# A change to a kernel

A Trainium2 kernel in raw Bass. Each change is traced through the code before it is run; then its result is given, and at the end why.

## The inputs

From the reference program:

~~~python
kernel_name = 'mk_pixart_resid_d2_seqx_r4_76b3ec'
~~~

The reference program's inputs, by name, type and shape:

~~~text
x: float32 [1, 2048, 256]
ctx_1024: float32 [1, 1601, 256]
condB_tau: float32 [1]
fside_BxS2_0: float32 [1, 1601]
condB_pt: float32 [1]
_lenS2: int32 [1]
L0_xcond_Wq: float32 [256, 256]
L0_xcond_bq: float32 [256]
L0_xcond_Wk: float32 [256, 256]
L0_xcond_bk: float32 [256]
L0_xcond_Wv: float32 [256, 256]
L0_xcond_bv: float32 [256]
L0_xcond_Wo: float32 [256, 256]
L0_xcond_bo: float32 [256]
L0_ffn_router_w: float32 [8, 256]
L0_ffn_router_b: float32 [8]
L0_ffn_expert_w: float32 [8, 256, 256]
L0_ffn_expert_b: float32 [8, 256]
L1_xcond_W_a: float32 [256, 256]
L1_xcond_W_c: float32 [256, 512]
L1_ffn_slot_init: float32 [64, 256]
L1_ffn_w1: float32 [512, 128]
L1_ffn_b1: float32 [128]
L1_ffn_w2: float32 [128, 64]
L1_ffn_b2: float32 [64]
L1_ffn_tau: float32 [1]
L1_ffn_Wih: float32 [768, 256]
L1_ffn_Whh: float32 [768, 256]
L1_ffn_bih: float32 [768]
L1_ffn_bhh: float32 [768]
L1_ffn_wq: float32 [256, 64]
L1_ffn_bq: float32 [64]
L1_ffn_wk: float32 [256, 64]
L1_ffn_bk: float32 [64]
L1_ffn_wv: float32 [256, 256]
L1_ffn_bv: float32 [256]
L1_ffn_ln_g: float32 [256]
L1_ffn_ln_b: float32 [256]
L1_ffn_wvp: float32 [256, 256]
L1_ffn_bvp: float32 [256]
L1_ffn_wo: float32 [256, 256]
L1_ffn_bo: float32 [256]
~~~

## The kernel

This version passes the check below. Parts that the changes do not touch are left out, as marked.

~~~python
from contextlib import ExitStack
import concourse.bass as bass
from concourse import mybir
F32 = mybir.dt.float32
BF16 = mybir.dt.bfloat16
I32 = mybir.dt.int32
ALU = mybir.AluOpType
ACT = mybir.ActivationFunctionType
AX = mybir.AxisListType
P = 128
T, D = 2048, 256
S = 1601
H, E = 16, 16
KT = D // P
CT = 512
NC = T // CT
TT = CT // P
HG = 4
# ... lines 19 to 24 left out
NS, TOPK = 64, 8
DQ, DH = 64, 128
# ... lines 27 to 32 left out
RING = 3
# ... lines 34 to 36 left out
K_PARTS = len(PART_OF_ROW)
# ... lines 38 to 99 left out
JOBS += [("gb0", f"e{NE - 1}", 4, 4), ("gb1", "gb0", 2, 4), ("t2a", "gb1", 11, 3), ("t2b", "t2a", 2, 3),
         ("score0", "t2b", 3, 3), ("score1", "score0", 2, 3), ("aTa", "score1", 13, 3), ("aTb", "aTa", 2, 3),
         ("z0", "aTb", 3, 9), ("z1", "z0", 8, 9), ("t3a", "z1", 20, 3), ("t3b", "t3a", 2, 3), ("h", "t3b", 3, 5),
         ("logits", "h", 6, 2), ("slots", "logits", 14, 6), ("alphaT", "slots", 4, 3)]
def places():
    fixed = sorted([(q, q + 3) for q in O_AT] + [(q, q + 2) for q in M_AT])
    ring, at = [(0, 0), (0, 0)], {}
    for name, after, lag, hold in JOBS:
# ... lines 108 to 115 left out
        at[name] = q
# ... lines 117 to 119 left out
def job_numbers():
    order = [("m", 0)]
    for c in range(NC):
# ... lines 123 to 129 left out
        if c == 0:
            first = len(order)
# ... lines 132 to 134 left out
    numbers = {job: (0, i) for i, job in enumerate(order[:first])}
    numbers.update({job: (1 - i % 2, i // 2 + (first if i % 2 else 0)) for i, job in enumerate(order[first:])})
# ... lines 137 to 143 left out
HALF_JOBS = (["ot", "y", "t1", "router", "e0", "e1", "gateT"] + [f"e{i}" for i in range(2, NE // 2)]
             + ["gb", "t2", "score", "aT", "z", "t3", "h", "logits", "slots", "alphaT"])
HALF_JOB = {name: divmod(i, 2)[::-1] for i, name in enumerate(HALF_JOBS)}
HALF_BANKS = ((RING, 0), (RING + 1, 1))
# ... lines 148 to 153 stand in the diff
    with ExitStack() as ctx:
        def sb(name, shape, dt=F32):
            return ctx.enter_context(nc.sbuf_tensor(name, shape, dt))
        def ps(name, shape, dt=F32):
# ... lines 158 to 160 left out
        q_parts = nc.dram_tensor("q_parts", (3, D, T), BF16, kind="Internal").ap()
        d_parts = nc.dram_tensor("d_parts", (3, ST * P), BF16, kind="Internal").ap()
        x3_dram = nc.dram_tensor("x3", (T, D), F32, kind="Internal").ap().rearrange("(a p) d -> p a d", p=P)
        x_dram = io["x"].rearrange("(a p) d -> p a d", p=P)
# ... lines 165 to 167 left out
        qst = sb("q_stack", [P, NG, HG, CT], BF16)
        v_sb = sb("v_heads", [P, ST, H, 32])
        probs_raw = sb("probs", [P, 2 * HG * CT])
# ... lines 171 to 175 left out
        attc_raw = sb("attn_chunk", [P, NG * CT])
        att = attc_raw[:, 0:2 * CT].rearrange("p (t d) -> p t d", t=TT)
        attT = attc_raw[:, 2 * CT:4 * CT].rearrange("p (k n) -> p k n", k=KT)
        o_raw = sb("o_unnormed", [P, CT])
# ... lines 180 to 186 stand in the diff
                  for places in ([(kst_raw, 3 * HG * S // 2 + a * (S + 1) // 2) for a in range(3)],
                                 [(alphaT_raw, 0), (alphaT_raw, (S + 1) // 2), (attc_raw, 0)])]
        q_part = [raw[:, at:at + 3 * CT // 2].bitcast(BF16).rearrange("p (a t) -> p a t", a=3)
                  for raw, at in ((probs_raw, KT * S), (kst_raw, 3 * HG * S // 2 + 3 * (S + 1) // 2))]
        xb = sb("xb", [P, TT, D])
        xn = sb("xn", [P, TT, D + 1])
        xnT = sb("xnT", [P, KT, CT])
        work = sb("work", [P, TT, W])
        work2 = sb("work2", [P, TT, W])
        hT = sb("hT", [P, CT])
        q32 = work[:].rearrange("p t w -> p (t w)").rearrange("p (m n) -> p m n", m=2)
        rest = work2[:].rearrange("p t w -> p (t w)").rearrange("p (m n) -> p m n", m=2)
        ident = sb("ident", [P, P])
# ... lines 200 to 209 left out
        wa = attc_flat[:, 3 * CT:3 * CT + KT * D].rearrange("p (k n) -> p k n", k=KT)
# ... lines 211 to 253 left out
        lg, lgr, elg, alpha = (work[:].rearrange("p t w -> p (t w)")[:, TT * NS * i:TT * NS * (i + 1)]
# ... lines 255 to 257 left out
        at = [0]
        def late(n_rows, *shape):
            n = 1
            for x in shape:
                n *= x
            a = kst_raw[0:n_rows, at[0]:at[0] + n]
            at[0] += n
            assert at[0] <= H * S // 2
            if len(shape) == 2:
                a = a.rearrange("p (a b) -> p a b", a=shape[0])
            return a
# ... lines 269 to 275 stand in the diff
        b_qk = late(DQ, 2)
        rz, gate_n, hid_n, s_new, comm, y_ln = late(NS, 2 * D), late(NS, D), late(NS, D), late(NS, D), late(NS, D), late(NS, D)
        vec = late(NS, D)
        sT = late(P, KT, NS)
# ... lines 280 to 286 stand in the diff
        ps_m = ps("ps_m", [P, RING + 2, CT])
        ps_o = ps("ps_o", [P, CT])
        ps_x = ps_m[:, RING + 1, :]
        names = """ld_const ld_early ld_cond ld_encwin ld_expert ld_delta delta_stored ld_delta_k ld_ones ld_fill ld_k ld_slot
# ... lines 291 to 299 left out
            p_gh p_wvo p_wvo_sb p_t p_tb
            p_si p_siT_ps p_siT p_gi p_rz p_sig p_npre p_n p_snew p_snT_ps p_snT p_qkv p_qkT p_lg
            p_nmax p_exp p_attn p_attT_ps p_attT p_comm p_var p_rstd p_y p_yT_ps p_yT
            p_svo p_svo_sb out_psum out_ready out_stored""".split()
# ... lines 304 to 314 left out
        def bank(job, c):
            return ps_m[:, RING + JOB[job, c][0], :]
# ... lines 317 to 324 left out
        def taken(ins, job, c):
            ins.then_inc(bank_taken[JOB[job, c][0]], 1)
# ... lines 327 to 333 left out
        def half_bank(job, h):
            return ps_m[:, HALF_BANKS[h][HALF_JOB[job][0]], :]
# ... lines 336 to 343 left out
        def takes_half(ins, job, h):
            ins.then_inc(half_taken[h][HALF_JOB[job][0]], 1)
# ... lines 346 to 350 left out
        def tiles(h):
            return slice(HT * h, HT * h + HT)
        def cols(h):
            return slice(HC * h, HC * h + HC)
        def of_half(h, i):
            return work[:, tiles(h), :].rearrange("p t w -> p (t w)")[:, HT * NS * i:HT * NS * (i + 1)]\
                .rearrange("p (t n) -> p t n", t=HT)
        block = ctx.enter_context(nc.Block())
        const_loads = [
            (iota_w[:], io["c_iota"].partition_broadcast(P)), (rank[:], io["c_rank"].partition_broadcast(P)),
            (wc[:], io["L1_W_cT"].rearrange("(k p) n -> p k n", p=P)),
            (w1[:], io["w1"].rearrange("(k p) n -> p k n", p=P)),
            (w2[:], io["w2"]),
            (rw[:], io["router_wT"].rearrange("(k p) n -> p k n", p=P)),
            (rb[:], io["router_b"].partition_broadcast(P)),
            (bo0[:], io["L0_bo"].partition_broadcast(P)),
            (b2[:], io["b2"].partition_broadcast(P)),
            (b1[:], io["b1"].rearrange("(p a) -> p a", a=1)),
            (slotT[:], io["slot_initT"].rearrange("(k p) n -> p k n", p=P)),
            (wa, io["L1_W_aT"].rearrange("(k p) n -> p k n", p=P)),
            (wo_rows[:], io["L0_WoT"].rearrange("(k p) n -> p k n", p=P)),
        ]
        eb_loads = [(eb[NX * t:NX * t + NX, t, :], io["expert_b"]) for t in range(TT)]
        slot_loads = [
            (wihT, io["WihT"].rearrange("(k p) n -> p k n", p=P)), (whhT, io["WhhT"].rearrange("(k p) n -> p k n", p=P)),
            (wqs, io["wq"].rearrange("(k p) n -> p k n", p=P)), (wks, io["wk"].rearrange("(k p) n -> p k n", p=P)),
            (wvs, io["wv"].rearrange("(k p) n -> p k n", p=P)), (wvps, io["wvp"].rearrange("(k p) n -> p k n", p=P)),
# ... lines 378 to 384 stand in the diff
        N_FILL = 16 * len(eb_loads)
        k_cols = [(i * CT, min(CT, S - i * CT)) for i in range((S + CT - 1) // CT)]
        N_BLOCKS = len(BLOCKS)
        def part(b, a):
# ... lines 389 to 392 left out
        def v_psum(i):
            return ps_m[0:rows_of(i), i % RING, 0:D] if i < V_EARLY else ps_o[0:rows_of(i), 0:D]
        def block_cols(b):
            return k_cols[BLOCKS[b][1]][1] if BLOCKS[b][0] == "K" else CT
        def k_loads(g):
            return K_PARTS + (g == 3)
        def move_k(eng, g, rows, done, first_col=0, end_col=S):
            m, first = g * HG // (P // E), g * HG % (P // E)
            for j in rows:
                eng.dma_start(kst[16 * j:16 * j + 16, HG * g:HG * g + HG, first_col:end_col],
                              k_part[m][PART_OF_ROW[j]][E * first:E * (first + HG), first_col:end_col]).then_inc(done, 16)
        def move_q(eng, g, rows):
            m, first = g * HG // (P // E), g * HG % (P // E)
            for j in rows:
                part = [a for start, a, copies in PART_GROUPS for _ in range(copies)][j]
                eng.dma_start(qst[16 * j:16 * j + 16, g, :, :], q_part[m][E * first:E * (first + HG), part, :])\
# ... lines 409 to 412 left out
        def load_q(eng, g, chunk):
            for j, part, n in PART_GROUPS:
                for i in range(n):
                    src = q_parts[part, HG * E * g:HG * E * (g + 1), chunk * CT:chunk * CT + CT]
# ... lines 417 to 419 left out
        def _(sp):
            def load_w(i, name):
                sp.dma_start(wqkv[:, i], io[name].rearrange("(k p) n -> p k n", p=P)).then_inc(w_loaded[i], 16)
            def load_ctx(i):
                at_col, n = k_cols[i]
                sp.dma_start(ctxT[:, :, at_col:at_col + n],
                             io["ctxT"].rearrange("(k p) s -> p k s", p=P)[:, :, at_col:at_col + n])\
# ... lines 427 to 439 left out
            sp.dma_start(qst[DELTA_ROW:DELTA_ROW + 3, :, :, :].rearrange("p g h t -> p g (h t)"),
                         ones_sb[0:3, :].unsqueeze(1).broadcast_to((3, NG, HG * CT))).then_inc(s["ld_ones"], 16)
# ... lines 442 to 450 left out
            rows = range(K_PARTS)
# ... lines 452 to 473 left out
            move_k(sp, 2, rows, k_loaded[2])
# ... lines 475 to 483 left out
            move_k(sp, 3, rows, k_loaded[3])
# ... lines 485 to 489 left out
            for k in range(KT):
                sp.dma_start(expert_w[:, k, :], io["expert_wT"][k]).then_inc(s["ld_expert"], 16)
# ... lines 492 to 509 left out
            sp.wait_ge(s["qk_ready"], HG * SLOTS * NC)
            for dst, src in slot_loads:
                sp.dma_start(dst, src).then_inc(s["ld_slot"], 16)
            store_x3(NC - 1)
# ... lines 514 to 526 stand in the diff
            pool.memset(eps[:], 1e-5)
            pool.memset(neg_big[:], -BIG)
            pool.memset(ones_sb, 1.0).then_inc(s["consts_set"], 1)
            pool.memset(xn[:, :, D:D + 1], 1.0)
# ... lines 531 to 563 left out
            pool.dma_start(enc_win[:], io["ctxT"].rearrange("(k p) s -> p k s", p=P)[:, :, bass.ds(w0, W)])\
# ... lines 565 to 598 left out
        def _(act):
            act.dma_start(delta_a[:], io["fside"]).then_inc(s["ld_delta"], 16)
            act.dma_start(cond[:], io["cond"]).then_inc(s["ld_cond"], 16)
            act.dma_start(win_i[:, 0:1], io["lenS2"].partition_broadcast(P)).then_inc(s["ld_cond"], 16)
            act.dma_start(ident[:], io["c_ident"]).then_inc(s["ld_early"], 16)
# ... lines 604 to 618 left out
            def block_mid(b):
                act.wait_ge(s["blk_rest"], b + 1)
                act.copy(part(b, 1), rest[:, b % 2, 0:block_cols(b)]).then_inc(s["blk_mid"], 1)
            def take_v(st):
# ... lines 623 to 626 left out
                act.copy(v_sb[0:n, st, :, 0:E], v_psum(st).rearrange("p (h e) -> p h e", h=H)).then_inc(s["v_taken"], 1)
            def step(kind, *args):
# ... lines 629 to 651 left out
                if kind == "N":
# ... lines 653 to 655 left out
                    for t in range(TT):
                        last = act.activation(xn[:, t, 0:D], (xa, xb)[i % 2][:, t, :], ACT.Identity, bias=off[:, t:t + 1],
                                              scale=rstd[:, t:t + 1])
                    last.then_inc(s["xn_ready"], 1)
                if kind == "T":
                    act.wait_ge(s["xnT_psum"], args[0] + 1)
                    act.copy(xnT[:], ps_m[:, RING:RING + 2, :]).then_inc(s["xnT_ready"], 1)
# ... lines 663 to 665 left out
                if kind == "X":
                    act.wait_ge(s["win_psum"], 2)
                    act.copy(win_v[:], ps_o[:].rearrange("p (k w) -> p k w", k=KT)).then_inc(s["win_copied"], 1)
# ... lines 669 to 677 left out
            def take_o(c, g):
# ... lines 679 to 681 left out
                act.copy(o_raw[:], ps_o[:]).then_inc(s["o_taken"], 1)
# ... lines 683 to 685 left out
            def behind(c):
# ... lines 687 to 699 left out
                taken(act.copy(gateT[:], bank("gateT", c)[0:TT * NX, 0:P]), "gateT", c)
# ... lines 701 to 707 left out
                for t in range(TT):
                    if t == 2:
                        yield AT["score1"] + 6
                    last = act.activation(work2[:, t, :], work[:, t, :], ACT.Exp, bias=st4[:, 0, t:t + 1],
                                          accum_out=rowsum[:, t:t + 1])
                last.then_inc(s["rowsum_ready"], 1)
# ... lines 714 to 717 left out
                for i in range(2):
                    yield AT[f"z{i}"] + 8
                    wait_filled(act, f"z{i}", c)
                    taken(act.activation(work[:, 2 * i:2 * i + 2, :].rearrange("p a w -> p (a w)"),
                                         bank(f"z{i}", c), ACT.Tanh), f"z{i}", c)
# ... lines 723 to 728 left out
                taken(act.activation(hT[:], bank("h", c), ACT.Gelu, bias=hbias[:, 0:1]), "h", c)
                yield AT["logits"] + 8
                act.wait_ge(s["lg_ready"], c + 1)
                for t in range(TT):
                    last = act.activation(elg[:, t, :], lg[:, t, :], ACT.Exp, bias=st4[:, 1, t:t + 1])
# ... lines 734 to 740 stand in the diff
                    g, st = k // ST, k % ST
                    if st == 1 and (g or c):
                        take_o(c, g - 1)
# ... lines 744 to 751 left out
            def take_turned(name, h, dst):
                wait_half_filled(act, name, h)
                takes_half(act.copy(dst[:, :, cols(h)], half_bank(name, h).rearrange("p (k n) -> p k n", k=KT)), name, h)
# ... lines 755 to 757 left out
            def take_gates(h):
                wait_half_filled(act, "gateT", h)
                takes_half(act.copy(gateT[0:HT * NX, :], half_bank("gateT", h)[0:HT * NX, 0:P]), "gateT", h)
            def window_exp(h):
                act.wait_ge(s["negmax_ready"], NC + h)
                act.activation(tail[:, tiles(h)], st4[:, 0, tiles(h)], ACT.Exp, bias=neg_big[:, 0:1])
                for t in range(HT * h, HT * h + HT):
                    last = act.activation(work2[:, t, :], work[:, t, :], ACT.Exp, bias=st4[:, 0, t:t + 1],
                                          accum_out=rowsum[:, t:t + 1])
                last.then_inc(s["rowsum_ready"], 1)
            def window_tanh(h):
                wait_half_filled(act, "z", h)
                takes_half(act.activation(work[:, tiles(h), :].rearrange("p a w -> p (a w)"), half_bank("z", h), ACT.Tanh), "z", h)
            def gelu(h):
                wait_half_filled(act, "h", h)
                takes_half(act.activation(hT[:, cols(h)], half_bank("h", h)[:, 0:HC], ACT.Gelu, bias=hbias[:, 0:1]), "h", h)
            def slot_exp(h):
                act.wait_ge(s["lg_ready"], NC + h)
                for t in range(HT):
                    last = act.activation(of_half(h, 2)[:, t, :], of_half(h, 0)[:, t, :], ACT.Exp,
                                          bias=st4[:, 1, HT * h + t:HT * h + t + 1])
# ... lines 779 to 786 stand in the diff
            router_exp(0)
            take_turned("t1", 1, xnT)
            take_gates(0)
            router_exp(1)
# ... lines 791 to 806 left out
            for k in range(KT):
                last = act.activation(wvo[:, k, :], ps_o[:, D * k:D * k + D], ACT.Identity, scale=slot_cols[:, 0, k:k + 1])
            last.then_inc(s["p_wvo_sb"], 1)
# ... lines 810 to 816 left out
            act.activation(att_s, ps_x[0:NS, 0:NS], ACT.Exp, bias=small[:, 2:3], scale=DQ ** -0.5,
                           accum_out=small[:, 3:4]).then_inc(s["p_exp"], 1)
        @block.tensor
        def _(pe):
            def project(b):
                kind, i, m = BLOCKS[b]
                at_col, n = k_cols[i] if kind == "K" else (0, CT)
# ... lines 824 to 946 left out
            def turn_o(n):
                pe.wait_ge(s["o_taken"], n + 1)
                bank_free(pe, "o", n)
                for t in range(TT):
                    mm = pe.transpose(bank("o", n)[:, P * t:P * t + P], o_raw[:, P * t:P * t + P], ident[:])
                filled(mm, "o", n)
            def product(out, lhsT, rhs, first=True, last=True):
                for k in range(KT):
                    mm = pe.matmul(out, lhsT[:, k, :], rhs[:, k, :], start=(first and k == 0), stop=(last and k == KT - 1))
                return mm
            def keep_warm(n, out):
                for _ in range(n):
                    pe.matmul(out, ident[:], wc[:, 0:KT, :], start=True, stop=True)
            def slot_gates():
                pe.wait_ge(s["ld_slot"], 16 * len(slot_loads))
                product(ps_e[0][0:NS, :], slotT, whhT[:, :, 0:2 * D], last=False)
                product(ps_e[1][0:NS, 0:D], slotT, whhT[:, :, 2 * D:3 * D]).then_inc(s["p_gh"], 1)
            def slot_output():
                pe.wait_ge(s["ld_slot"], 16 * len(slot_loads))
                for k in range(KT):
                    mm = product(ps_o[:, D * k:D * k + D], wvpT[:, :, P * k:P * k + P], wos)
                mm.then_inc(s["p_wvo"], 1)
            def slot_columns():
                pe.wait_ge(s["ld_slot"], 16 * len(slot_loads))
                for m in range(KT):
                    mm = product(ps_e[1][:, D + m:D + m + 1], wvps[:, :, P * m:P * m + P], slot_cols[:, 1, :].unsqueeze(2))
# ... lines 973 to 979 stand in the diff
                    if t == 2:
                        yield AT[name] + 1
                    mm = pe.transpose(bank(name, c)[:, P * t:P * t + P], src[:, t, P * k:P * k + P], ident[:])
                filled(mm, name, c)
            def rows_by(name, c, tiles, rows, weights):
                bank_free(pe, name, c)
                for i, t in enumerate(tiles):
                    if i:
                        yield AT[name] + i
                    for k in range(KT):
                        mm = pe.matmul(bank(name, c)[:, D * i:D * i + D], rows[:, k, P * t:P * t + P], weights[:, k, :],
                                       start=(k == 0), stop=(k == KT - 1))
                filled(mm, name, c)
            def behind(c):
# ... lines 994 to 1016 left out
                for t in range(TT):
                    for k in range(KT):
                        mm = pe.matmul(bank("router", c)[:, NX * t:NX * t + NX], xnT[:, k, P * t:P * t + P],
# ... lines 1020 to 1061 left out
                for i in range(2):
# ... lines 1063 to 1067 left out
                    for t in range(2):
                        tok = P * (2 * i + t)
                        o = bank(name, c)[:, D * t:D * t + D]
                        for k in range(KT):
                            yield AT[name] + 4 * t + k
                            pe.matmul(o, aT[:, k, tok:tok + P], win_v[:, k, :], start=(k == 0), stop=False)
                        for k in range(KT):
                            yield AT[name] + 4 * t + 2 + k
                            mm = pe.matmul(o, xnT[:, k, tok:tok + P], wc[:, KT + k, :], start=False, stop=(k == KT - 1))
# ... lines 1077 to 1086 left out
                for half in range(2):
                    at = slice(half * CT // 2, half * CT // 2 + CT // 2)
                    for k in range(KT):
                        yield AT["h"] + 2 * half + k
                        mm = pe.matmul(bank("h", c)[:, at], w1[:, k, :], xnT[:, k, at], start=(k == 0), stop=(k == KT - 1))
# ... lines 1092 to 1095 left out
                for t in range(TT):
                    mm = pe.matmul(bank("logits", c)[:, NS * t:NS * t + NS], hT[:, P * t:P * t + P], w2[:],
# ... lines 1098 to 1102 left out
                for t in range(TT):
                    yield AT["slots"] + t
                    mm = pe.matmul(bank("slots", c)[0:NS, 0:D + 1], alpha[:, t, :], xn[:, t, :],
                                   start=(t == 0), stop=(t == TT - 1))
# ... lines 1107 to 1114 stand in the diff
                for k in range(SLOTS):
                    g, st = k // ST, k % ST
                    n = rows_of(st)
                    if st == 0:
# ... lines 1119 to 1138 left out
            def turned_half(name, h, src):
                half_free(pe, name, h)
                for k in range(KT):
                    for t in range(HT):
                        mm = pe.transpose(half_bank(name, h)[:, HC * k + P * t:HC * k + P * t + P],
                                          src[:, HT * h + t, P * k:P * k + P], ident[:])
# ... lines 1145 to 1148 left out
            def rows_half(name, h, after, rows, weights):
                wait_half_taken(pe, after, h)
                half_free(pe, name, h)
                for t in range(HT):
                    for k in range(KT):
                        mm = pe.matmul(half_bank(name, h)[:, D * t:D * t + D], rows[:, k, HC * h + P * t:HC * h + P * t + P],
# ... lines 1155 to 1164 left out
            def expert_half(i, h):
                half_free(pe, f"e{i}", h)
                tok, j = HC * h + P * (i // 4), i % 4
# ... lines 1168 to 1171 left out
            def gates_half(h):
                pe.wait_ge(s["gate_ready"], NC + h)
                half_free(pe, "gateT", h)
                fills_half(pe.transpose(half_bank("gateT", h)[0:HT * NX, 0:P], hot8[:, tiles(h), :].rearrange("p t e -> p (t e)"),
                                        ident[:]), "gateT", h)
            def bias_half(h):
                wait_half_taken(pe, "gateT", h)
                half_free(pe, "gb", h)
                for t in range(HT):
                    mm = pe.matmul(half_bank("gb", h)[:, D * t:D * t + D], gateT[0:HT * NX, :], eb[0:HT * NX, t, :],
                                   start=True, stop=True)
                fills_half(mm, "gb", h)
            def window_half(h):
                half_free(pe, "z", h)
                for t in range(HT):
                    tok = HC * h + P * t
                    o = half_bank("z", h)[:, D * t:D * t + D]
                    for k in range(KT):
                        pe.matmul(o, xnT[:, k, tok:tok + P], wc[:, KT + k, :], start=(k == 0), stop=False)
                    if t == 0:
                        wait_half_taken(pe, "aT", h)
                    for k in range(KT):
                        mm = pe.matmul(o, attT[:, k, tok:tok + P], win_v[:, k, :], start=False, stop=(k == KT - 1))
                fills_half(mm, "z", h)
            def hidden_half(h):
                wait_half_taken(pe, "t3", h)
                half_free(pe, "h", h)
                for k in range(KT):
                    mm = pe.matmul(half_bank("h", h)[:, 0:HC], w1[:, k, :], xnT[:, k, cols(h)], start=(k == 0), stop=(k == KT - 1))
                fills_half(mm, "h", h)
            def logits_half(h):
                wait_half_taken(pe, "h", h)
                half_free(pe, "logits", h)
                for t in range(HT):
                    mm = pe.matmul(half_bank("logits", h)[:, NS * t:NS * t + NS], hT[:, HC * h + P * t:HC * h + P * t + P], w2[:],
                                   start=True, stop=True)
                fills_half(mm, "logits", h)
            def slots_half(h):
                pe.wait_ge(s["alpha_ready"], NC + h)
                half_free(pe, "slots", h)
                for t in range(HT):
                    mm = pe.matmul(half_bank("slots", h)[0:NS, 0:D + 1], of_half(h, 3)[:, t, :], xn[:, HT * h + t, :],
                                   start=(t == 0), stop=(t == HT - 1))
# ... lines 1215 to 1222 stand in the diff
            pe.wait_ge(s["max_taken"], UNITS * NG * NC)
            turned_half("ot", 0, att)
            turned_half("ot", 1, att)
# ... lines 1226 to 1275 left out
            for name in ("slots", "alphaT"):
                wait_half_taken(pe, name, 1)
            def transpose_slots(src, ready, done):
                pe.wait_ge(s[ready], 1)
                for k in range(KT):
                    mm = pe.transpose(ps_x[:, NS * k:NS * k + NS], src[:, P * k:P * k + P], ident[0:NS, 0:NS])
                mm.then_inc(s[done], 1)
            keep_warm(2, ps_m[:, 0, :])
            transpose_slots(vec, "p_si", "p_siT_ps")
            pe.wait_ge(s["p_siT"], 1)
            product(ps_e[0][0:NS, :], sT, wihT[:, :, 0:2 * D], first=False)
            product(ps_m[0:NS, 1, 0:D], sT, wihT[:, :, 2 * D:3 * D]).then_inc(s["p_gi"], 1)
            keep_warm(4, ps_m[:, 0, :])
            transpose_slots(s_new, "p_snew", "p_snT_ps")
            pe.wait_ge(s["p_snT"], 1)
            product(ps_e[0][0:DQ, 0:NS], wqs, sT)
            product(ps_e[1][0:DQ, 0:NS], wks, sT)
            product(ps_m[0:NS, 3, 0:D], sT, wvs).then_inc(s["p_qkv"], 1)
            pe.wait_ge(s["p_qkT"], 1)
            pe.matmul(ps_x[0:NS, 0:NS], qkT[:, 0, :], qkT[:, 1, :], start=True, stop=True).then_inc(s["p_lg"], 1)
            keep_warm(1, ps_m[:, 0, :])
            pe.wait_ge(s["p_attn"], 1)
            pe.transpose(ps_x[0:NS, P:P + NS], att_s, ident[0:NS, 0:NS]).then_inc(s["p_attT_ps"], 1)
            pe.wait_ge(s["p_attT"], 1)
            pe.matmul(ps_m[0:NS, 3, 0:D], att_sT, comm, start=True, stop=True).then_inc(s["p_comm"], 1)
            keep_warm(4, ps_m[:, 0, :])
# ... lines 1302 to 1316 stand in the diff
            def split(b):
                kind, i, m = BLOCKS[b]
                n = block_cols(b)
                dve.wait_ge(s["blk_hi"], b + 1)
# ... lines 1321 to 1353 left out
            def masks():
# ... lines 1355 to 1357 left out
                dve.tensor_copy(bv_rows, bv_cols.unsqueeze(2).broadcast_to((P, KT, P)))
# ... lines 1359 to 1368 left out
            def stats(src):
# ... lines 1370 to 1373 left out
                for t in range(TT):
                    last = dve.bn_aggr(mv[:, t, :], bst[:, t, :])
                last.then_inc(s["var_ready"], 1)
            def normal(src, n):
                dve.wait_ge(s["rstd_ready"], n)
                for t in range(TT):
                    last = dve.tensor_scalar(xn[:, t, 0:D], src[:, t, :], mv[:, t, 0:1], rstd[:, t:t + 1],
                                             ALU.subtract, ALU.mult)
                last.then_inc(s["xn_ready"], 1)
# ... lines 1383 to 1398 left out
            def step(kind, *args):
# ... lines 1400 to 1415 left out
                if kind == "u":
                    dve.wait_ge(s["hb_psum"], 1)
                    dve.tensor_tensor(hbias[:], ps_x[:, 0:1], b1[:], ALU.add)
                    dve.tensor_tensor(bo0[:], bo0[:], ps_x[:, W:W + D], ALU.add).then_inc(s["hb_ready"], 1)
                if kind == "w":
                    dve.wait_ge(s["win_psum"], 1)
                    dve.tensor_tensor(win_k[:], ps_x[:].rearrange("p (k w) -> p k w", k=KT),
                                      keep[:].unsqueeze(1).broadcast_to((P, KT, W)), ALU.mult).then_inc(s["win_masked"], 1)
# ... lines 1424 to 1451 left out
            def spread_stats(src, at):
# ... lines 1453 to 1459 left out
                for t in range(TT):
                    last = dve.bn_aggr(mv[:, t, :], bst[:, t, :])
                last.then_inc(s["var_ready"], 1)
            def behind(c):
# ... lines 1464 to 1500 left out
                for i in range(NE):
                    t, j = i // 4, i % 4
                    for e in (2 * j, 2 * j + 1):
# ... lines 1504 to 1507 left out
                        last = dve.scalar_tensor_tensor(out=xb[:, t, :], in0=bank(f"e{i}", c)[:, D * (e % 2):D * (e % 2) + D],
# ... lines 1509 to 1535 left out
                for t in range(TT):
                    if t == 2:
                        yield AT["score1"] + 9
                    last = dve.tensor_scalar(work[:, t, :], work2[:, t, :], st4[:, 6, t:t + 1], None, ALU.mult)
                last.then_inc(s["a_ready"], 1)
# ... lines 1541 to 1611 left out
            def stats_half(src, h):
# ... lines 1613 to 1616 left out
                for t in range(HT * h, HT * h + HT):
                    last = dve.bn_aggr(mv[:, t, :], bst[:, t, :])
                last.then_inc(s["var_ready"], 1)
            def normal_half(src, i, h):
                dve.wait_ge(s["rstd_ready"], norm_no(i, h))
                for t in range(HT * h, HT * h + HT):
                    last = dve.tensor_scalar(xn[:, t, 0:D], src[:, t, :], mv[:, t, 0:1], rstd[:, t:t + 1], ALU.subtract, ALU.mult)
                last.then_inc(s["xn_ready"], 1)
# ... lines 1625 to 1654 left out
            def take_expert(i, h):
                t, j = HT * h + i // 4, i % 4
                for e in (2 * j, 2 * j + 1):
# ... lines 1658 to 1660 left out
                    last = dve.scalar_tensor_tensor(out=xb[:, t, :], in0=half_bank(f"e{i}", h)[:, D * (e % 2):D * (e % 2) + D],
# ... lines 1662 to 1672 left out
            def window_weights(h):
# ... lines 1674 to 1680 left out
                for t in range(HT * h, HT * h + HT):
                    last = dve.tensor_scalar(work[:, t, :], work2[:, t, :], st4[:, 6, t:t + 1], None, ALU.mult)
                last.then_inc(s["a_ready"], 1)
# ... lines 1684 to 1762 left out
            window_scores(1)
            normal_half(xres, 2, 0)
            window_max(1)
# ... lines 1766 to 1772 stand in the diff
            third_sum(1).then_inc(s["x3_ready"], 1)
            stats_half(xres, 1)
            add_slots(0)
            normal_half(xres, 2, 1)
# ... lines 1777 to 1783 stand in the diff
            dve.tensor_scalar(small[:, 0:1], slot_acc[:, D:D + 1], 1e-8, None, ALU.add)
            dve.drain()
            dve.reciprocal(small[:, 1:2], small[:, 0:1])
            dve.drain()
            dve.tensor_scalar(vec, slot_acc[:, 0:D], small[:, 1:2], None, ALU.mult).then_inc(s["p_si"], 1)
            def copy_T(ready, done):
                dve.wait_ge(s[ready], 1)
                dve.tensor_copy(sT, ps_x[:, 0:KT * NS].rearrange("p (k n) -> p k n", k=KT)).then_inc(s[done], 1)
            copy_T("p_siT_ps", "p_siT")
            dve.wait_ge(s["p_gi"], 1)
            dve.tensor_tensor(rz, ps_e[0][0:NS, :], b_ih[:, 0:2 * D], ALU.add).then_inc(s["p_rz"], 1)
            dve.tensor_tensor(gate_n, ps_m[0:NS, 1, 0:D], b_ih[:, 2 * D:3 * D], ALU.add)
# ... lines 1796 to 1801 left out
            dve.tensor_tensor(s_new, slot0, gate_n, ALU.subtract)
# ... lines 1803 to 1806 left out
            copy_T("p_snT_ps", "p_snT")
            dve.wait_ge(s["p_qkv"], 1)
            for i in range(2):
                dve.tensor_scalar(qkT[:, i, :], ps_e[i][0:DQ, 0:NS], b_qk[:, i:i + 1], None, ALU.add)
            dve.tensor_tensor(comm, ps_m[0:NS, 3, 0:D], b_v, ALU.add).then_inc(s["p_qkT"], 1)
            dve.wait_ge(s["p_lg"], 1)
            dve.tensor_reduce(small[:, 4:5], ps_x[0:NS, 0:NS], AX.X, ALU.max)
# ... lines 1814 to 1820 left out
            dve.tensor_copy(att_sT, ps_x[0:NS, P:P + NS]).then_inc(s["p_attT"], 1)
            dve.wait_ge(s["p_comm"], 1)
            dve.tensor_tensor(y_ln, s_new, ps_m[0:NS, 3, 0:D], ALU.add)
            dve.drain()
            dve.bn_stats(bst[0:NS, 0, :], y_ln)
            dve.drain()
# ... lines 1827 to 1840 stand in the diff
    from concourse import mybir as _mybir
    from concourse.bass_utils import run_bass_kernel_spmd
    x = {k: np.asarray(v) for k, v in inputs.items()}
    def by_rows(a):
        return a.reshape(NG, HG, E, -1).transpose(0, 2, 1, 3).reshape(a.shape)
    arrays = {
        "x": x["x"][0], "ctxT": x["ctx_1024"][0].T, "fside": np.pad(x["fside_BxS2_0"][0], (0, ST * P - S)).reshape(ST, P),
        "lenS2": x["_lenS2"],
        "cond": np.concatenate([by_rows(x["L0_xcond_bq"]).reshape(KT, P).T, by_rows(x["L0_xcond_bk"]).reshape(KT, P).T]
                               + [np.broadcast_to(x[name], (P, 1)) for name in ("condB_tau", "condB_pt", "L1_ffn_tau")]
                               + [x["L0_xcond_bv"].reshape(KT, P).T], axis=1),
        "L0_WqT": by_rows(x["L0_xcond_Wq"]).T, "L0_WkT": by_rows(x["L0_xcond_Wk"]).T, "L0_WvT": x["L0_xcond_Wv"].T,
        "L0_WoT": x["L0_xcond_Wo"].T,
        "L0_bo": x["L0_xcond_bo"],
        "router_wT": x["L0_ffn_router_w"].T, "router_b": x["L0_ffn_router_b"],
        "expert_wT": x["L0_ffn_expert_w"].transpose(2, 0, 1).reshape(KT, P, NX * D), "expert_b": x["L0_ffn_expert_b"],
        "L1_W_aT": x["L1_xcond_W_a"].T, "L1_W_cT": x["L1_xcond_W_c"].T,
        "slot_init": x["L1_ffn_slot_init"], "slot_initT": x["L1_ffn_slot_init"].T,
        "w1": x["L1_ffn_w1"], "b1": x["L1_ffn_b1"], "w2": x["L1_ffn_w2"], "b2": x["L1_ffn_b2"],
        "WihT": x["L1_ffn_Wih"].T, "WhhT": x["L1_ffn_Whh"].T,
        "bih": x["L1_ffn_bih"], "bhh": x["L1_ffn_bhh"], "wq": x["L1_ffn_wq"], "bq": x["L1_ffn_bq"],
        "wk": x["L1_ffn_wk"], "bk": x["L1_ffn_bk"], "wv": x["L1_ffn_wv"], "bv": x["L1_ffn_bv"],
        "wvp": x["L1_ffn_wvp"], "wvpT": x["L1_ffn_wvp"].T,
        "slot_cols": np.stack([x[f"L1_ffn_{name}"].reshape(KT, P).T for name in ("ln_g", "ln_b", "bvp")], axis=1),
        "wo": x["L1_ffn_wo"], "L1_bo": x["L1_ffn_bo"],
# ... lines 1866 to 1870 left out
    io = {k: nc.dram_tensor(f"in_{k}", a.shape, _mybir.dt.from_np(a.dtype), kind="ExternalInput").ap() for k, a in arrays.items()}
    io["out"] = nc.dram_tensor("out_0", (T, D), _mybir.dt.float32, kind="ExternalOutput").ap()
    build(nc, io)
    r = run_bass_kernel_spmd(nc, [{f"in_{k}": a for k, a in arrays.items()}], core_ids=[0])
    return r.results[0]["out_0"].reshape(1, T, D)
~~~

## The check

Each version is built for the chip and then run in the instruction-level simulator with its race detector on. The run must end, and the outputs must be finite and agree with the reference within bounds. A version can fail by a data race, a semaphore race, a deadlock, NaN or inf, wrong values, a read of memory that it has not written, or a refusal by the build. The simulator fills memory that was never written with NaN and refuses most reads of bytes that still belong to an earlier tile.

## Change 1, to the kernel above

~~~diff
--- before.py
+++ after.py
@@ -148,6 +148,8 @@
 HT = TT // 2
 HC = CT // 2
 NORMS = NC + 3 * (NC - 1)
+def out_bank(c, i):
+    return (0, RING)[(c + (c == NC - 1 and i)) % 2]
 def rows_of(st):
     return LAST if st == ST - 1 else P
 def build(nc, io):
@@ -180,7 +182,7 @@
         scratch = sb("scratch", [P, CT])
         wo_rows = sb("wo_rows", [P, KT, D])
         alphaT_raw = sb("alphaT", [P, T])
-        alphaT = alphaT_raw[0:NS + 1, :]
+        alphaT = alphaT_raw[:, 0:T // 2]
         xa = sb("xa", [P, TT, D])
         attc_flat = attc_raw[:]
         k_part = [[raw[:, at:at + (S + 1) // 2].bitcast(BF16) for raw, at in places]
@@ -269,7 +271,7 @@
         wihT, whhT = late(P, KT, 3 * D), late(P, KT, 3 * D)
         wqs, wks = late(P, KT, DQ), late(P, KT, DQ)
         wvs, wvps, wos = late(P, KT, D), late(P, KT, D), late(P, KT, D)
-        wvpT, wvo, tb = late(P, KT, D), late(P, KT, D), late(P, KT, NS)
+        wvpT, wvo, tb = late(P, KT, D), late(P, KT, D), late(P, KT, P)
         slot_cols, t_col = late(P, 3, KT), late(P, KT)
         b_ih, b_hh = late(NS, 3 * D), late(NS, 3 * D)
         b_v, slot0 = (late(NS, D) for _ in range(2))
@@ -280,7 +282,8 @@
         qkT = late(DQ, 2, NS)
         att_s = late(NS, NS)
         att_sT = late(NS, NS)
-        svo = late(NS + 1, D)
+        yT = late(P, KT, P)
+        svo, bo_rows = late(P, D), late(P, D)
         small = late(NS, 16)
         x_end = probs_raw[:].rearrange("p (a d) -> p a d", d=D)
         ps_e = [ps(f"ps_e{i}", [P, CT]) for i in range(2)]
@@ -378,7 +381,7 @@
             (wos, io["wo"].rearrange("(k p) n -> p k n", p=P)),
             (wvpT, io["wvpT"].rearrange("(k p) n -> p k n", p=P)), (slot_cols, io["slot_cols"]),
             (b_ih, io["bih"].partition_broadcast(NS)), (b_hh, io["bhh"].partition_broadcast(NS)),
-            (b_v, io["bv"].partition_broadcast(NS)), (slot0, io["slot_init"]), (svo[NS:NS + 1, :], io["L1_bo"].unsqueeze(0)), (b_qk[:, 0:1], io["bq"].rearrange("(p a) -> p a", a=1)),
+            (b_v, io["bv"].partition_broadcast(NS)), (slot0, io["slot_init"]), (bo_rows, io["L1_bo"].partition_broadcast(P)), (b_qk[:, 0:1], io["bq"].rearrange("(p a) -> p a", a=1)),
             (b_qk[:, 1:2], io["bk"].rearrange("(p a) -> p a", a=1)),
         ]
         N_CONST = 16 * len(const_loads)
@@ -514,13 +517,18 @@
             sp.wait_ge(s["x3_stored"], 16 * NC)
             sp.dma_start(x_end, x3_dram).then_inc(s["x_end_loaded"], 16)
             out = io["out"].rearrange("(a p) d -> p a d", p=P)
-            for c in range(NC):
+            def store_out(first, end):
+                sp.dma_start(out[:, first:end, :], x_end[:, first:end, :]).then_inc(s["out_stored"], 16)
+            for c in range(NC - 1):
                 sp.wait_ge(s["out_ready"], c + 1)
-                sp.dma_start(out[:, TT * c:TT * c + TT, :], x_end[:, TT * c:TT * c + TT, :]).then_inc(s["out_stored"], 16)
+                store_out(TT * c, TT * c + TT)
+            for i in range(HT):
+                sp.wait_ge(s["out_ready"], NC + i)
+                store_out(TT * (NC - 1) + 2 * i, TT * (NC - 1) + 2 * i + 2)
             for g in range(NG):
                 sp.wait_ge(q_loaded[g], 96 * NC)
                 sp.wait_ge(m_loaded[g], 32 * NC)
-            sp.wait_ge(s["out_stored"], 16 * NC)
+            sp.wait_ge(s["out_stored"], 16 * (NC + HT - 1))
         @block.gpsimd
         def _(pool):
             pool.memset(neg_half[:], -0.5)
@@ -734,7 +742,7 @@
                 last.then_inc(s["elg_ready"], 1)
                 yield AT["alphaT"] + 2
                 wait_filled(act, "alphaT", c)
-                taken(act.copy(alphaT[0:NS, c * CT:c * CT + CT], bank("alphaT", c)[0:NS, :]), "alphaT", c)
+                taken(act.copy(alphaT[:, c * HC:c * HC + HC], bank("alphaT", c)[:, 0:HC]), "alphaT", c)
             def chunk(c):
                 work = begin(behind(c - 1)) if c else None
                 for k in range(SLOTS):
@@ -779,8 +787,8 @@
                 last.then_inc(s["elg_ready"], 1)
             def take_alphaT(h):
                 wait_half_filled(act, "alphaT", h)
-                at = CT * (NC - 1) + HC * h
-                takes_half(act.copy(alphaT[0:NS, at:at + HC], half_bank("alphaT", h)[0:NS, 0:HC]), "alphaT", h)
+                at = HC * (NC - 1) + P * h
+                takes_half(act.copy(alphaT[:, at:at + P], half_bank("alphaT", h)[:, 0:P]), "alphaT", h)
             take_turned("ot", 0, attT)
             take_turned("ot", 1, attT)
             take_turned("t1", 0, xnT)
@@ -973,7 +981,7 @@
                 mm.then_inc(s["p_t"], 1)
             def slot_bias():
                 pe.wait_ge(s["p_tb"], 1)
-                product(ps_m[0:NS, 2, 0:D], tb, wos, last=False)
+                product(ps_m[:, 2, 0:D], tb, wos, last=False)
             def turned(name, c, src, k):
                 bank_free(pe, name, c)
                 for t in range(TT):
@@ -1107,8 +1115,9 @@
                 filled(mm, "slots", c)
                 yield AT["alphaT"]
                 bank_free(pe, "alphaT", c)
-                for t in range(TT):
-                    mm = pe.transpose(bank("alphaT", c)[0:NS, P * t:P * t + P], alpha[:, t, :], ident[:])
+                for t in range(0, TT, 2):
+                    mm = pe.transpose(bank("alphaT", c)[:, HT * NS * t // 2:HT * NS * t // 2 + P],
+                                      alpha[:, t:t + 2, :].rearrange("p t n -> p (t n)"), ident[:])
                 filled(mm, "alphaT", c)
             def chunk(c):
                 work = begin(behind(c - 1)) if c else None
@@ -1215,8 +1224,7 @@
                 fills_half(mm, "slots", h)
             def alphaT_half(h):
                 half_free(pe, "alphaT", h)
-                for t in range(HT):
-                    mm = pe.transpose(half_bank("alphaT", h)[0:NS, P * t:P * t + P], of_half(h, 3)[:, t, :], ident[:])
+                mm = pe.transpose(half_bank("alphaT", h)[:, 0:P], of_half(h, 3).rearrange("p t n -> p (t n)"), ident[:])
                 fills_half(mm, "alphaT", h)
             for b in range(2):
                 pe.wait_ge(bank_taken[b], 1 + max(n for bank_no, n in JOB.values() if bank_no == b))
@@ -1302,15 +1310,22 @@
             transpose_slots(y_ln, "p_y", "p_yT_ps")
             pe.wait_ge(s["p_yT"], 1)
             pe.wait_ge(s["p_wvo_sb"], 1)
-            product(ps_m[0:NS, 2, 0:D], sT, wvo, first=False).then_inc(s["p_svo"], 1)
+            product(ps_m[:, 2, 0:D], yT, wvo, first=False).then_inc(s["p_svo"], 1)
             keep_warm(1, ps_m[:, 0, :])
             pe.wait_ge(s["p_svo_sb"], 1)
             for c in range(NC):
                 if c >= 2:
                     pe.wait_ge(s["out_ready"], c - 1)
-                for t in range(TT):
-                    mm = pe.matmul(ps_m[:, 2 * (c % 2) + t // 2, D * (t % 2):D * (t % 2) + D],
-                                   alphaT[:, CT * c + P * t:CT * c + P * t + P], svo, start=True, stop=True)
+                for i in range(HT):
+                    at = HC * c + P * i
+                    if c == NC - 1 and i:
+                        pe.wait_ge(s["out_ready"], NC - 1)
+                    for j in range(2):
+                        rows = slice(NS * j, NS * j + NS)
+                        mm = pe.matmul(ps_m[:, out_bank(c, i) + j, D * i:D * i + D], alphaT[rows, at:at + P], svo[rows, :],
+                                       start=True, stop=True)
+                    if c == NC - 1 and i == 0:
+                        mm.then_inc(s["out_psum"], 1)
                 mm.then_inc(s["out_psum"], 1)
         @block.vector
         def _(dve):
@@ -1766,7 +1781,7 @@
             dve.wait_ge(s["p_t"], 1)
             dve.tensor_tensor(t_col, ps_e[1][:, D:D + KT], slot_cols[:, 2, :], ALU.add)
             dve.drain()
-            dve.tensor_copy(tb, t_col.unsqueeze(2).broadcast_to((P, KT, NS))).then_inc(s["p_tb"], 1)
+            dve.tensor_copy(tb, t_col.unsqueeze(2).broadcast_to((P, KT, P))).then_inc(s["p_tb"], 1)
             window_weights(1)
             slot_top(0)
             slot_weights(0)
@@ -1777,7 +1792,6 @@
             dve.tensor_tensor(b_ih[:, 0:2 * D], b_ih[:, 0:2 * D], b_hh[:, 0:2 * D], ALU.add)
             dve.wait_ge(s["p_gh"], 1)
             dve.tensor_tensor(hid_n, ps_e[1][0:NS, 0:D], b_hh[:, 2 * D:3 * D], ALU.add)
-            dve.memset(alphaT_raw[NS:NS + 1, :], 1.0)
             slot_top(1)
             slot_weights(1)
             add_slots(1)
@@ -1827,14 +1841,27 @@
             dve.bn_aggr(small[:, 7:9], bst[0:NS, 0, :]).then_inc(s["p_var"], 1)
             dve.wait_ge(s["p_rstd"], 1)
             dve.tensor_scalar(y_ln, y_ln, small[:, 7:8], small[:, 10:11], ALU.subtract, ALU.mult).then_inc(s["p_y"], 1)
-            copy_T("p_yT_ps", "p_yT")
+            dve.wait_ge(s["p_yT_ps"], 1)
+            for k in range(KT):
+                copy = dve.tensor_copy(yT[:, k, :].rearrange("p (a n) -> p a n", a=2),
+                                       ps_x[:, NS * k:NS * k + NS].unsqueeze(1).broadcast_to((P, 2, NS)))
+            copy.then_inc(s["p_yT"], 1)
             dve.wait_ge(s["p_svo"], 1)
-            dve.tensor_copy(svo[0:NS, :], ps_m[0:NS, 2, 0:D]).then_inc(s["p_svo_sb"], 1)
+            dve.tensor_tensor(svo, ps_m[:, 2, 0:D], bo_rows, ALU.add).then_inc(s["p_svo_sb"], 1)
             dve.wait_ge(s["x_end_loaded"], 16)
-            for c in range(NC):
+            def add_output(c, pairs):
+                n = len(pairs)
+                tok = x_end[:, TT * c + 2 * pairs[0]:TT * c + 2 * pairs[0] + 2 * n, :].rearrange("p (i j) d -> p j i d", j=2)
+                first = out_bank(c, pairs[0])
+                out = ps_m[:, first:first + 2, D * pairs[0]:D * pairs[0] + D * n]\
+                    .rearrange("p j (i d) -> p j i d", d=D)
+                dve.tensor_tensor(tok, tok, out, ALU.add).then_inc(s["out_ready"], 1)
+            for c in range(NC - 1):
                 dve.wait_ge(s["out_psum"], c + 1)
-                tok = x_end[:, TT * c:TT * c + TT, :].rearrange("p (b a) d -> p b (a d)", b=2)
-                dve.tensor_tensor(tok, tok, ps_m[:, 2 * (c % 2):2 * (c % 2) + 2, :], ALU.add).then_inc(s["out_ready"], 1)
+                add_output(c, (0, 1))
+            for i in range(HT):
+                dve.wait_ge(s["out_psum"], NC + i)
+                add_output(NC - 1, (i,))
 def kernel(**inputs):
     import numpy as np
     import concourse.bacc as bacc
~~~

### Trace

1. Hunks in order.
- `out_bank(c, i)`: bank 0 or 3 (`RING`).
- `alphaT` becomes [128, 1024].
- `tb` becomes [128, KT, 128].
- New `yT`, `bo_rows`; `svo` is [128, 256].
- `L1_bo` loads into `bo_rows`; the length of `slot_loads` is unchanged.
- SP: five stores, final wait `16 * (NC + HT - 1)`.
- ACT: two narrower `alphaT` copies on 128 partitions.
- PE: `slot_bias` on 128 partitions; paired transposes in `behind` and `alphaT_half`; `p_svo` product from `yT`; output matmuls by row tile.
- DVE: wider `tb`; ones-row memset removed; `yT` copies; `svo` add; `add_output`.

Constants: NC=4, TT=4, HT=2, HC=256, NS=64, KT=2.

2. Does `late` still fit under `H * S // 2` = 12808 floats? wihT+whhT 3072; wqs+wks 256 (3328); wvs, wvps, wos 1536 (4864); wvpT, wvo, tb 512+512+256 (6144); slot_cols, t_col 8 (6152); b_ih, b_hh 1536 (7688); b_v, slot0 512 (8200); b_qk 2 (8202); rz 512 plus five of 256 (9994); vec 256 (10250); sT 128 (10378); qkT, att_s, att_sT 256 (10634); yT 256, svo 256, bo_rows 256 (11402); small 16 (11418). That is 45672 of 51232 bytes; lines 269 to 286 are all visible, so the assert holds. `bo_rows` is loaded behind `sp.wait_ge(s["qk_ready"], HG * SLOTS * NC)`, the wait that ends the use of `kst`.

3. Layout of `alphaT`. In `behind`, t=0 writes bank columns 2·64·0//2 = 0..128 and t=2 writes 256//2 = 128..256. The input `alpha[:, t:t+2, :]` is a contiguous [128, 128]; after the transpose, tile t lies on partitions 0-63 and tile t+1 on 64-127. ACT copies `[:, 0:HC]`, all written, to columns 256c. For the last chunk `at = 768 + 128h`: 768..896 and 896..1024, from one transpose of `of_half(h, 3)`, [128, 2·64]. PE reads `alphaT[rows, at:at + P]` with `at = HC * c + P * i`: c=0,i=1 gives 128; c=3,i=1 gives 896. Pair i, rows j is token tile 2i+j. All 1024 columns on all 128 partitions are written by ACT. `filled`, `taken`, `fills_half`, `takes_half` still occur once per job, and PE passes `wait_half_taken(pe, name, 1)` for "alphaT" before the tail.

New writes reach partitions 64-127 of `alphaT_raw`, which `k_part[1]` aliases. The first copy comes in `behind(0)`, during chunk 1, and the same columns on partitions 0-63 were overwritten at that point. `move_k` for g=2 and g=3 reads both partition halves; PE consumes all four groups in chunk 0, with the `k_loaded` waits in left-out lines.

4. Does moving the bias change values? Before, the ones row added `L1_bo` once per token. Now each token receives Σ alpha·(svo + bo), which equals the old result when the alpha row sums to 1. `alpha` is formed from `elg` (Exp of shifted logits); the normalising lines are left out. The printed names `slot_top` and `slot_weights` fit a normalised top-k softmax, and nothing printed shows another sum. The memset carried no wait or increment.

5. Bank 2 accumulation. `slot_bias` has `start` at k=0 and now writes 128 partitions; `tb` is fully written by the broadcast copy before `p_tb`. The second `product(..., yT, wvo, first=False)` adds on the same 128 partitions and columns 0:256. The Trainium skill, "PSUM — Partial Sum Buffer", says a first matmul clears the written bits over the whole bank on the quadrants it writes. Is another first matmul issued in bank 2 on partitions 64-127 in between? `HALF_BANKS = ((3, 0), (4, 1))` uses banks 3, 0, 4, 1; `keep_warm` in the tail uses bank 0; the slot products use banks 1, 3, 4. Bank 2 stays untouched in the printed lines. The call site of `slot_bias` is left out.

6. `yT`. `transpose_slots(y_ln, ...)` writes `ps_x[:, 0:128]` on 128 partitions. After `p_yT_ps`, k=0 copies columns 0..64 twice into `yT[:, 0, :]`, k=1 columns 64..128. One PSUM input each, disjoint outputs, increment on the second copy of a FIFO queue. Duplicated columns give rows 64-127 equal to rows 0-63 of the product.

7. `svo` add: one PSUM input, one SBUF input, both from partition 0. Is the DMA into `bo_rows` ordered before this read? PE waits `ld_slot >= 16 * len(slot_loads)` in `slot_gates`, later increments `p_svo`, and DVE waits `p_svo`. The chain covers all loads.

8. Output matmuls. Operands `alphaT[rows]` and `svo[rows]` both start at partition 0 (j=0) or 64 (j=1), K=64, M=128, N=256, output at partition 0. The Trainium skill, "TensorE: Matmul & The Clock Gate", requires the tile row to match the operands' start partition, among 0/32/64/96; 64 qualifies. Different row tiles of one tiling mode must not write one bank and quadrant unordered: j=0 uses `out_bank`, j=1 the next bank.
- c=0: banks 0,1 for i=0 and 1. c=1: banks 3,4. c=2: banks 0,1.
- c=3: i=0 gives (3+0)%2=1, banks 3,4; i=1 gives (3+True)%2=0, banks 0,1, columns 256:512.

Banks 0 and 3 take only row tile 0, banks 1 and 4 only row tile 64 in this loop. Earlier full-height writes (`keep_warm(1)` into bank 0) precede the `p_svo` wait chain in PE order, and matmuls complete in program order. Every matmul has `start=True`, so the second column half clears bits only, and data remains.

9. Earlier readers of those banks. Bank 1 (`gate_n`), bank 3 (`y_ln` add), bank 4 (`yT` copies) are read by DVE before the add that increments `p_svo_sb`, which PE awaits.

10. Bank reuse against `out_ready`. c=2 waits ≥1: the add of c=0 on banks 0,1 is finished. c=3 waits ≥2: the add of c=1 on banks 3,4 is finished. c=3,i=1 waits ≥3: the add of c=2 on banks 0,1 is finished. While DVE reads 3,4 for the fourth add, PE writes 0,1.

11. Counts. `out_psum`: 1, 2, 3, then 4 after i=0, then 5. At i=0 of c=3 the `mm` gets one increment; the trailing one lands on the `mm` of i=1, j=1. DVE waits 1, 2, 3, `NC + 0` = 4, 5. `out_ready` reaches 5; SP waits 1, 2, 3, 4, 5. Stores cover tiles 0:4, 4:8, 8:12, 12:14, 14:16; five times 16 = 80 = 16·(4+2−1). Each semaphore has one incrementing engine, and the `out_stored` wait takes the full total. No cycle: PE's wait for 3 needs `out_psum` 3, already issued.

12. `add_output` shapes. c=1, pairs (0,1): `tok` is tiles 4:8 as [p, j, i, d], tile 2i+j; `out` is banks 3:5, columns 0:512 as [p, j, i, d]. c=3, pairs (1,): tiles 14:16, banks 0:2, columns 256:512. Three free dimensions, one PSUM input, in place on identical patterns, mapping as in step 3. The fifth add writes tiles 14:16 while the store reads 12:14.

13. No step reached a failure. The riskiest new accesses are the partition-64 matmuls, kept apart by `out_bank(c, i) + j`, and the reuse of banks 0,1 in the last chunk, closed by `pe.wait_ge(s["out_ready"], NC - 1)`. The remaining doubt is the alpha row sum of step 4. The forecast is a pass.

Verdict before the run: it passes the check (chance of passing: 77 in 100).

### Result

The version passed the check. It also gave the right result on a Trainium2 chip.

## Why change 1 passed

A near version failed with a data race:

~~~text
PsumBankConflict: PSUM bank conflict (core 0): DVE READ(ps_m) and the earlier PE WRITE(ps_m) both use PSUM bank 5, partitions 0-31, and nothing orders them: the earlier instruction is PE instruction #3478 and engine DVE is only synchronized with PE instructions through #3477.
Prior Instruction I-8867 :  PE Matmult out=[dt.float32@ps_m_set+1792:[[2560, 128], [1, 256]]] in=[dt.float32@k_stack_set+10890:[[12816, 64], [1, 256]], dt.float32@alphaT_set+896:[[2048, 64], [1, 128]]] start_tensor_calc=True stop_tensor_calc=True tile_size=(64, 128) tile_position=(0, 0) 
[cut]
~~~

From that version to this one:

~~~diff
--- before.py
+++ after.py
@@ -149,5 +149,6 @@
 HC = CT // 2
 NORMS = NC + 3 * (NC - 1)
-OUT_BANKS = (0, RING)
+def out_bank(c, i):
+    return (0, RING)[(c + (c == NC - 1 and i)) % 2]
 def rows_of(st):
     return LAST if st == ST - 1 else P
@@ -1318,7 +1319,9 @@
                 for i in range(HT):
                     at = HC * c + P * i
+                    if c == NC - 1 and i:
+                        pe.wait_ge(s["out_ready"], NC - 1)
                     for j in range(2):
                         rows = slice(NS * j, NS * j + NS)
-                        mm = pe.matmul(ps_m[:, OUT_BANKS[c % 2] + j, D * i:D * i + D], alphaT[rows, at:at + P], svo[rows, :],
+                        mm = pe.matmul(ps_m[:, out_bank(c, i) + j, D * i:D * i + D], alphaT[rows, at:at + P], svo[rows, :],
                                        start=True, stop=True)
                     if c == NC - 1 and i == 0:
@@ -1850,5 +1853,6 @@
                 n = len(pairs)
                 tok = x_end[:, TT * c + 2 * pairs[0]:TT * c + 2 * pairs[0] + 2 * n, :].rearrange("p (i j) d -> p j i d", j=2)
-                out = ps_m[:, OUT_BANKS[c % 2]:OUT_BANKS[c % 2] + 2, D * pairs[0]:D * pairs[0] + D * n]\
+                first = out_bank(c, pairs[0])
+                out = ps_m[:, first:first + 2, D * pairs[0]:D * pairs[0] + D * n]\
                     .rearrange("p j (i d) -> p j i d", d=D)
                 dve.tensor_tensor(tok, tok, out, ALU.add).then_inc(s["out_ready"], 1)
~~~

The weakest place is the last chunk, where `out_psum` is raised after i=0, so DVE adds the first pair while PE computes the second.

The near version used `OUT_BANKS[c % 2] + j`, which puts both pairs of c=3 in banks 3 and 4 of `ps_m`. The message names the PE side: `ps_m_set+1792` is 3·512+256 (bank 3, column 256), `alphaT_set+896` is 256·3+128, and `tile_position=(0, 0)` is j=0. That is the matmul of c=3, i=1, j=0, PE #3478. DVE was synchronized only through #3477, the PE instruction just before it. In the printed loop the matmul before c=3, i=1, j=0 is the one that raises `out_psum` to 4, and the only DVE read of `ps_m` between the waits for 4 and 5 is `add_output(NC - 1, (0,))` on columns 0:256. The message's bank 5 is likely index 3 behind the two `ps_e` banks.

The rule comes from the Trainium skill, "PSUM — Partial Sum Buffer", and the message agrees: two engines on one bank and quadrant collide even on disjoint columns. On a chip that means an error status and wrong data; no chip run of the near version is shown.

Here `out_bank(3, 1)` is index (3+1)%2=0, so the second pair goes to banks 0 and 1 while DVE reads 3 and 4. Those banks were last read by the add of c=2, and `pe.wait_ge(s["out_ready"], NC - 1)` waits for 3, which is that add. No run of a version with the shift but without the wait is shown.

The trace in hindsight. Steps 8 and 10 decided it: c=3, i=1 moves to banks 0,1 behind the wait for 3, while DVE reads 3,4. Step 2's running sum holds: `svo` starts at 10634+256 = 10890, the offset in the message.

Step 8 is false in "precede the `p_svo` wait chain": `keep_warm(1, ps_m[:, 0, :])` stands after the product that increments `p_svo`, so that chain does not cover it; PE program order does.

Steps 3 (the `k_loaded` waits), 4 (the alpha row sum), 5 and 7 (call sites of `slot_bias` and `slot_gates`) rested on left-out lines. The pass and the chip result show that none of them caused a fault for these inputs. For step 4 they show that the output agrees within bounds, not that each alpha row sums to 1, since the values of `L1_bo` are not printed.

To carry over. When a PSUM result is split so that a reader is signalled earlier, list the bank of every matmul still to run after that signal; disjoint columns of one bank do not separate PE from DVE. If the later matmuls move to another bank, find the wait on that bank's last reader.
